# A change to a kernel

A Trainium2 kernel in raw Bass. Each change is traced through the code before it is run; then its result is given, and at the end why.

## The kernel

This version passes the check below.

~~~python
from contextlib import ExitStack
import concourse.bass as bass
from concourse import mybir
def conditional_residual_mlps(
    nc: bass.Bass,
    x: bass.AP,
    language: bass.AP,
    kind: bass.AP,
    W1: bass.AP,
    b1: bass.AP,
    W2: bass.AP,
    b2: bass.AP,
    gamma: bass.AP,
    beta: bass.AP,
    expert_wi: bass.AP,
    expert_wo: bass.AP,
    share_wi: bass.AP,
    share_wo: bass.AP,
    gate_vecs: bass.AP,
    gate_w1: bass.AP,
    gate_w2: bass.AP,
    out: bass.AP,
):
    f32 = mybir.dt.float32
    f32r = mybir.dt.float32r
    i32 = mybir.dt.int32
    ALU = mybir.AluOpType
    ACT = mybir.ActivationFunctionType
    AX = mybir.AxisListType
    B, S, D = x.shape
    L, _, A = W1.shape
    E, _, F = expert_wi.shape
    SH = share_wi.shape[0]
    T = gate_vecs.shape[0]
    G = SH + 1
    P = 128
    HB = P // A
    NH = B // HB
    HT = HB * S
    FC = F // P
    M = SH + E
    EPS = 1e-5
    assert S == P and D == P and HT == 512 and E == T + 1 and NH == 2 and FC == 4
    ALL, PARTS = None, (0, 1)
    EXTRA, BASE, PR = 2, B, B // 2
    SLOTS = EXTRA + BASE
    RUNS = ([("shared", 0, m, ALL) for m in range(SH)]
            + [("extra", x) for x in range(EXTRA)] + [("base", k) for k in range(BASE)]
            + [("shared", 1, m, part) for part in PARTS for m in range(SH)])
    SETS, RING = SH + SLOTS, M - SH
    UNITS = [(r, c) for r in range(len(RUNS)) for c in range(FC)]
    FIRST_SLOT, END_SLOT = SH, SH + SLOTS
    LAST = len(RUNS) - 1
    GATE_RUN = LAST - SH
    WARM, WARM_A = 8, 2
    NBUF = 3
    AHEAD = NBUF - 1
    PAIR = 2
    PAIRS = B // PAIR
    GATES = [END_SLOT * FC + 5, (GATE_RUN + 1) * FC + 1]
    BY_POOL = (0, 1)
    LAST_BY_ACT = (HB, HB + 1)
    MIXTURE_AT = [[(4 + i, i % G, b) for b in (2, 3) for i in range(G * (b - 2), G * (b - 1))],
                  [(4, 0, HB), (5, 0, HB + 1), (6, 1, HB), (7, 1, HB + 1), (9, 2, HB), (10, 2, HB + 1)]]
    HIGH_AT = {3: [(2, 0)], 4: [(2, 1)], 7: [(3, 0)], 8: [(3, 1)], 9: [(4, 0)], 10: [(4, 1)], 11: [(5, 0)], 12: [(5, 1)]}
    for w in range(SH + 3, SETS):
        HIGH_AT.update({(w - 3) * FC + 1: [(w, 0)], (w - 3) * FC + 3: [(w, 1)]})
    RESULTS = {16: 1, 18: 0}
    ctx = ExitStack()
    with ctx:
        def sb(name, shape, dt=f32):
            return ctx.enter_context(nc.sbuf_tensor(name, shape, dt))
        def sem(name):
            return ctx.enter_context(nc.semaphore(name))
        x_in = sb("x_in", [P, B, D])
        lang_p = sb("lang_p", [P, B], i32)
        kind_p = sb("kind_p", [P, B], i32)
        W1s = sb("W1s", [P, B, A])
        W2s = sb("W2s", [P, NH, D])
        b1_l = sb("b1_l", [L, HB, A])
        par_l = sb("par_l", [L, 3, D])
        gv = sb("gv", [P, T, E])
        gw1 = sb("gw1", [P, G, D])
        gw2 = sb("gw2", [P, G])
        w_raw = sb("w_raw", [P, 2, M, F])
        ident = sb("ident", [P, P])
        ones = sb("ones", [P, P])
        lang_no = sb("lang_no", [L, 1])
        one = sb("one", [1, 2])
        lang_f = sb("lang_f", [L, B])
        onehot = sb("onehot", [L, B])
        cols_c = sb("cols_c", [P, 3, B])
        warm = sb("warm", [P, HT], mybir.dt.bfloat16)
        xT = sb("xT", [P, B * S])
        hbd = sb("hbd", [P, NH, HT])
        xT_beta = sb("xT_beta", [P, B * S])
        z = sb("z", [P, B, D])
        stats = sb("stats", [P, B, 6])
        mv = sb("mv", [P, B, 2])
        minus_half = sb("minus_half", [P, PAIR])
        ve = sb("ve", [P, B])
        rstd = sb("rstd", [P, B])
        x1T = sb("x1T", [P, B * S])
        x1hl = sb("x1hl", [P, B, 2, S], f32r)
        xs = sb("xs", [P, B, 2, S], f32r)
        xe = sb("xe", [P, EXTRA, 2, S], f32r)
        wh = sb("wh", [P, 2, M, F], f32r)
        wl = sb("wl", [P, 2, M, F], f32r)
        hh = sb("hh", [P, NBUF, HT], f32r)
        hl = sb("hl", [P, NBUF, HT], f32r)
        mix = sb("mix", [P, G, B * S])
        gq = sb("gq", [P, T, E])
        gm = sb("gm", [P, T])
        gs = sb("gs", [P, T])
        kind_f = sb("kind_f", [P, B])
        seq_no = sb("seq_no", [P, B])
        key = sb("key", [P, B])
        sq = sb("sq", [P, B, B])
        sq2 = sb("sq2", [P, B, B])
        rank = sb("rank", [P, B])
        ts = sb("ts", [P, PR, 2])
        pd = sb("pd", [P, PR])
        tri = sb("tri", [P, PR, PR])
        before = sb("before", [P, PR])
        xr = sb("xr", [P, EXTRA, PR])
        xm = sb("xm", [P, EXTRA, PR])
        xu = sb("xu", [P, EXTRA, PR])
        xw = sb("xw", [P, EXTRA, PR])
        N_TAB = 2 * B + 2 * EXTRA
        tab = sb("tab", [P, N_TAB])
        tab_i = sb("tab_i", [P, N_TAB], i32)
        code = sb("code", [P, 2 * B + EXTRA * PR])
        picked = sb("picked", [P, 2 * T, 2 * B + EXTRA * PR])
        wslot = sb("wslot", [P, 2 * B + EXTRA * PR])
        es = sb("es", [P, B, S])
        ex = sb("ex", [P, EXTRA, S])
        gprod = sb("gprod", [P, NH, HB, G])
        gmax = sb("gmax", [P, NH, HB])
        ge = sb("ge", [P, NH, HB, G])
        gsum = sb("gsum", [P, NH, HB])
        grec = sb("grec", [P, NH, HB])
        g = sb("g", [P, NH, HB, G])
        prod = sb("prod", [P, G, S])
        prod2 = sb("prod2", [P, G // 2, S])
        prod1 = sb("prod1", [P, PAIR, S])
        comb = sb("comb", [P, B, S])
        last = sb("last", [P, HB, S])
        o_sb = sb("o_sb", [P, B, D])
        bank = [ctx.enter_context(nc.psum_tensor(f"bank{n}", [P, 512], f32)) for n in range(8)]
        h_ps = bank[0:NBUF]
        b1_ps = bank[1]
        cols_ps = bank[0]
        acc = bank[3:5]
        xt_ps = [bank[5], bank[3]]
        w1_ps = bank[6]
        y_ps = [bank[7], bank[5]]
        zt_ps = [bank[1:3], [bank[6], bank[5]]]
        gh_ps = bank[6]
        gl_ps = gh_ps[:, P:]
        last_acc = bank[7]
        t_ps = [bank[5], bank[5], bank[0], bank[1]]
        s_lang, s_kind, s_b1in, s_par, s_gv, s_gate = (
            sem(n) for n in ("s_lang", "s_kind", "s_b1in", "s_par", "s_gv", "s_gate"))
        s_x = [sem(f"s_x_half{h}") for h in range(NH)]
        s_w1 = [sem(f"s_w1_half{h}") for h in range(NH)]
        s_w2 = [sem(f"s_w2_half{h}") for h in range(NH)]
        s_wi = [sem(f"s_wi{w}") for w in range(SETS)]
        s_wo = [sem(f"s_wo{w}") for w in range(SETS)]
        s_ident = sem("s_ident")
        s_gb = sem("s_gb")
        s_ones = sem("s_ones")
        s_langno = sem("s_langno")
        s_zero = sem("s_zero")
        s_onehot = sem("s_onehot")
        s_warm = sem("s_warm")
        s_one = sem("s_one")
        s_cols = sem("s_cols")
        s_colsc = sem("s_colsc")
        s_xt = sem("s_xt")
        s_xtc = sem("s_xtc")
        s_h0 = sem("s_h0")
        s_h0a = [sem(f"s_h0a{h}") for h in range(NH)]
        s_y = sem("s_y")
        s_xb = sem("s_xb")
        s_stat = sem("s_stat")
        s_mv = sem("s_mv")
        s_rstd = sem("s_rstd")
        s_z = sem("s_z")
        s_zt = sem("s_zt")
        s_x1 = sem("s_x1")
        s_x1h = sem("s_x1h")
        s_x1l = sem("s_x1l")
        s_wh = [sem(f"s_wh{w}") for w in range(SETS)]
        s_wl = [sem(f"s_wl{w}") for w in range(SETS)]
        s_mm1 = sem("s_mm1")
        s_hh = sem("s_hh")
        s_hl = sem("s_hl")
        s_mm2 = sem("s_mm2")
        s_out = sem("s_out")
        s_gvq = sem("s_gvq")
        s_gve = sem("s_gve")
        s_gvp = sem("s_gvp")
        s_seqno = sem("s_seqno")
        s_tab = sem("s_tab")
        s_wslot = sem("s_wslot")
        s_xs = [sem(f"s_xs_pair{p}") for p in range(PR)]
        s_xe = sem("s_xe")
        s_es_base = sem("s_es_base")
        s_es = sem("s_es")
        s_ret = sem("s_ret")
        s_ga = sem("s_ga")
        s_gp = sem("s_gp")
        s_gl = sem("s_gl")
        s_gd = sem("s_gd")
        s_ge = sem("s_ge")
        s_g = sem("s_g")
        s_comb = sem("s_comb")
        s_ot = sem("s_ot")
        s_o = sem("s_o")
        s_store = sem("s_store")
        s_last = sem("s_last")
        s_part = sem("s_part")
        s_dve = sem("s_dve")
        s_pool = sem("s_pool")
        def half(h):
            return slice(h * HB, (h + 1) * HB)
        def cols(h):
            return slice(h * HT, (h + 1) * HT)
        def seq(b):
            return slice(b * S, (b + 1) * S)
        def pair(n):
            return slice(n * PAIR * S, (n + 1) * PAIR * S)
        def on_all(row):
            return row.rearrange("(a b) -> a b", a=1).to_broadcast([P, B])
        READS = [2 if run[0] == "base" else 1 for run in RUNS]
        def reads_until(r):
            return sum(READS[:r + 1])
        def set_of(r):
            return RUNS[r][2] if RUNS[r][0] == "shared" else r - FIRST_SLOT + SH
        def buf(w):
            return w if w < SH else SH + (w - SH) % RING
        def freed(w):
            return (FIRST_SLOT + w - SH - RING + 1) * FC
        def tokens(row, part):
            if part is ALL:
                return row
            n = S // len(PARTS)
            return row.rearrange("p (s t) -> p s t", t=S)[:, :, part * n:(part + 1) * n]
        def packed(row, r):
            run = RUNS[r]
            if run[0] == "shared":
                return row if run[3] is ALL else row[:, 0:HT // len(PARTS)].rearrange("p (s t) -> p s t", s=HB)
            return row[:, 0:S] if run[0] == "extra" else row[:, 0:2 * S].rearrange("p (s t) -> p s t", s=2)
        def x_of(r, lo):
            run = RUNS[r]
            if run[0] == "extra":
                return xe[:, run[1], lo, :]
            if run[0] == "base":
                return xs[:, run[1] // 2 * 2:run[1] // 2 * 2 + 2, lo, :]
            _, h, m, part = run
            n = S // len(PARTS)
            return x1hl[:, half(h), lo, slice(0, S) if part is ALL else slice(part * n, (part + 1) * n)]
        def acc_of(r):
            if RUNS[r][0] != "shared":
                return packed(acc[r % 2][:, :], r)
            _, h, m, part = RUNS[r]
            return tokens((last_acc if part is not ALL and m == SH - 1 else acc[r % 2])[:, :], part)
        results = list(RESULTS.values()) + list(range(len(RESULTS), PAIRS))
        block = ctx.enter_context(nc.Block())
        def load_adapters(engine, h, js):
            langs = []
            for j in js:
                lang = engine.value_load(lang_p[0:1, h * HB + j:h * HB + j + 1], min_val=0, max_val=L - 1)
                engine.dma_start(W1s[:, h * HB + j, :],
                                 W1[bass.ds(lang, 1), :, :].rearrange("l d a -> (l d) a")).then_inc(s_w1[h], 16)
                langs.append(lang)
            for j, lang in zip(js, langs):
                engine.dma_start(W2s[A * j:A * j + A, h, :],
                                 W2[bass.ds(lang, 1), :, :].rearrange("l a d -> (l a) d")).then_inc(s_w2[h], 16)
        @block.sync
        def _(sp):
            sp.dma_start(lang_p[:, :], on_all(language)).then_inc(s_lang, 16)
            sp.dma_start(x_in[:, half(0), :], x[half(0), :, :].rearrange("b s d -> s b d")).then_inc(s_x[0], 16)
            sp.dma_start(kind_p[:, :], on_all(kind)).then_inc(s_kind, 16)
            def load_wi(w, src):
                if w >= SH + RING:
                    sp.wait_ge(s_wl[w - RING], 2)
                sp.dma_start(w_raw[:, 0, buf(w), :], src).then_inc(s_wi[w], 16)
            def load_wo(w, src):
                sp.dma_start(w_raw[:, 1, buf(w), :].rearrange("p (c d) -> p c d", d=D),
                             src.rearrange("(c p) d -> p c d", p=P)).then_inc(s_wo[w], 16)
            def table(n, top):
                return sp.value_load(tab_i[0:1, n:n + 1], min_val=0, max_val=top)
            def load_slot(k):
                e = table(2 * B + k if k < EXTRA else B + k - EXTRA, E - 1)
                load_wi(SH + k, expert_wi[bass.ds(e, 1), :, :].rearrange("e d f -> (e d) f"))
                load_wo(SH + k, expert_wo[bass.ds(e, 1), :, :].rearrange("e f d -> (e f) d"))
            def put_back(p, order):
                sp.wait_ge(s_es, p + 1)
                for i in range(2):
                    sp.dma_start(mix[:, 0, :].rearrange("p (b s) -> p b s", s=S)[:, bass.ds(order[2 * p + i], 1), :],
                                 es[:, 2 * p + i:2 * p + i + 1, :]).then_inc(s_ret, 16)
            load_wi(0, share_wi[0, :, :])
            sp.wait_ge(s_lang, 16)
            load_adapters(sp, 0, (0, 1))
            load_adapters(sp, 1, range(HB))
            load_wo(0, share_wo[0, :, :])
            for m in range(1, SH):
                load_wi(m, share_wi[m, :, :])
                load_wo(m, share_wo[m, :, :])
            sp.wait_ge(s_tab, 1)
            order = [table(n, B - 1) for n in range(B)]
            sp.wait_ge(s_tab, 2)
            extras = [table(2 * B + EXTRA + k, B - 1) for k in range(EXTRA)]
            for k in range(RING):
                load_slot(k)
            sp.dma_start(gw1[:, :, :], gate_w1.rearrange("(i p) d -> p i d", p=P)).then_inc(s_gate, 16)
            sp.dma_start(gw2[:, :], gate_w2).then_inc(s_gate, 16)
            sp.wait_ge(s_x1h, PAIRS)
            sp.wait_ge(s_x1l, PAIRS)
            for k, b in enumerate(extras):
                sp.dma_start(xe[:, k:k + 1, :, :].bitcast(f32), x1hl[:, :, :, :].bitcast(f32)[:, bass.ds(b, 1), :, :]).then_inc(s_xe, 16)
            for n, b in enumerate(order):
                sp.dma_start(xs[:, n:n + 1, :, :].bitcast(f32), x1hl[:, :, :, :].bitcast(f32)[:, bass.ds(b, 1), :, :]).then_inc(s_xs[n // 2], 16)
            for k in range(RING, SLOTS):
                load_slot(k)
            for p in range(PR):
                put_back(p, order)
            for i, n in enumerate(list(RESULTS.values()) + list(range(len(RESULTS), PAIRS))):
                b = slice(n * PAIR, (n + 1) * PAIR)
                sp.wait_ge(s_o, i + 1)
                sp.dma_start(out[b, :, :].rearrange("b s d -> s b d"), o_sb[:, b, :]).then_inc(s_store, 16)
            sp.wait_ge(s_store, 16 * PAIRS)
        @block.gpsimd
        def _(pool):
            chain = [0]
            def link(ins):
                chain[0] += 1
                ins.then_inc(s_pool, 1)
                pool.wait_ge(s_pool, chain[0])
            nc.gpsimd.iota(lang_no[:, :], pattern=[[0, 1]], base=0, channel_multiplier=1,
                           allow_small_or_imprecise_dtypes=True).then_inc(s_langno, 1)
            nc.gpsimd.iota(seq_no[:, :], pattern=[[1, B]], base=0, channel_multiplier=0,
                           allow_small_or_imprecise_dtypes=True).then_inc(s_seqno, 1)
            link(nc.gpsimd.memset(ident[:, :], 0.0))
            nc.gpsimd.affine_select(out=ident[:, :], in_=ident[:, :], compare_op=ALU.not_equal, fill=1.0,
                                    base=0, pattern=[[-1, P]], channel_multiplier=1).then_inc(s_ident, 1)
            pool.dma_start(par_l[:, 1, :], gamma).then_inc(s_gb, 16)
            pool.dma_start(par_l[:, 2, :], beta).then_inc(s_gb, 16)
            pool.dma_start(gv[:, :, :].rearrange("p t e -> p (t e)"),
                           gate_vecs.rearrange("(o t) e -> o (t e)", o=1).to_broadcast([P, T * E])).then_inc(s_gv, 16)
            link(nc.gpsimd.memset(minus_half[:, :], -0.5))
            def inverse_deviation(n):
                pool.wait_ge(s_mv, PAIR * (n + 1))
                b = slice(n * PAIR, (n + 1) * PAIR)
                link(nc.gpsimd.tensor_scalar(ve[:, b], mv[:, b, 1], EPS, None, ALU.add))
                nc.gpsimd.tensor_tensor(rstd[:, b], ve[:, b], minus_half[:, :], ALU.pow).then_inc(s_rstd, 1)
            def weights_low(w, ks=(0, 1)):
                for k in ks:
                    pool.wait_ge(s_wh[w], k + 1)
                    nc.gpsimd.tensor_tensor(wl[:, k, buf(w), :], w_raw[:, k, buf(w), :],
                                            wh[:, k, buf(w), :].bitcast(f32), ALU.subtract).then_inc(s_wl[w], 1)
            inverse_deviation(0)
            inverse_deviation(1)
            inverse_deviation(2)
            inverse_deviation(3)
            weights_low(1, (1,))
            weights_low(2)
            for w in range(SH, SETS):
                weights_low(w)
            pool.wait_ge(s_g, 1)
            for b in BY_POOL:
                link(nc.gpsimd.tensor_tensor(prod[:, :, :], mix[:, :, seq(b)],
                                             g[:, 0, b, :].unsqueeze(2).to_broadcast([P, G, S]), ALU.mult))
                link(nc.gpsimd.tensor_tensor(prod2[:, :, :], prod[:, 0:2, :], prod[:, 2:4, :], ALU.add))
                link(nc.gpsimd.tensor_tensor(prod1[:, 0, :], prod2[:, 0, :], prod2[:, 1, :], ALU.add))
                nc.gpsimd.tensor_tensor(comb[:, b, :], prod1[:, 0, :], x1T[:, seq(b)], ALU.add).then_inc(s_part, 1)
            pool.wait_ge(s_g, 2)
            n, b, j = PAIRS - 1, slice(B - PAIR, B), slice(HB - PAIR, HB)
            pool.wait_ge(s_out, reads_until(LAST - 2))
            link(nc.gpsimd.tensor_tensor(prod[:, :, :].rearrange("p (i b) s -> p i b s", i=2),
                                         mix[:, 0:2, pair(n)].rearrange("p i (b s) -> p i b s", s=S),
                                         g[:, 1, j, 0:2].rearrange("p b i -> p i b").unsqueeze(3)
                                         .to_broadcast([P, 2, PAIR, S]), ALU.mult))
            link(nc.gpsimd.tensor_tensor(prod2[:, :, :], prod[:, 0:2, :], prod[:, 2:4, :], ALU.add))
            link(nc.gpsimd.tensor_tensor(prod1[:, :, :], prod2[:, :, :],
                                         x1T[:, pair(n)].rearrange("p (b s) -> p b s", s=S), ALU.add))
            pool.wait_ge(s_out, reads_until(LAST - 1))
            link(nc.gpsimd.tensor_tensor(prod[:, 0:2, :], mix[:, 2, pair(n)].rearrange("p (b s) -> p b s", s=S),
                                         g[:, 1, j, 2:3].to_broadcast([P, PAIR, S]), ALU.mult))
            nc.gpsimd.tensor_tensor(comb[:, b, :], prod1[:, :, :], prod[:, 0:2, :], ALU.add).then_inc(s_part, 1)
        @block.scalar
        def _(act):
            act.wait_ge(s_one, 1)
            nc.scalar.activation(one[:, 1:2], one[:, 0:1], ACT.Exp)
            act.dma_start(b1_l[:, :, :], b1.rearrange("l (r a) -> l r a", r=1).to_broadcast([L, HB, A])).then_inc(s_b1in, 16)
            act.dma_start(par_l[:, 0, :], b2).then_inc(s_par, 16)
            act.wait_ge(s_lang, 16)
            load_adapters(act, 0, (2, 3))
            act.dma_start(x_in[:, half(1), :], x[half(1), :, :].rearrange("b s d -> s b d")).then_inc(s_x[1], 16)
            def add_beta(h, js=range(HB)):
                act.wait_ge(s_colsc, 2)
                act.wait_ge(s_xtc, h + 1)
                for b in (h * HB + j for j in js):
                    nc.scalar.activation(xT_beta[:, seq(b)], xT[:, seq(b)], ACT.Identity,
                                         bias=cols_c[:, 2, b:b + 1]).then_inc(s_xb, 1)
            def adapter_relu(h, js):
                act.wait_ge(s_h0, h + 1)
                act.wait_ge(s_colsc, 1)
                act.wait_ge(s_zero, 1)
                for j in js:
                    rows = slice(A * j, A * j + A)
                    nc.scalar.activation(hbd[rows, h, seq(j)], w1_ps[rows, seq(j)], ACT.Relu,
                                         bias=cols_c[rows, 0, h * HB + j:h * HB + j + 1]).then_inc(s_h0a[h], 1)
            def x1_high(n):
                act.wait_ge(s_x1, n + 1)
                nc.scalar.activation(x1hl[:, n * PAIR:(n + 1) * PAIR, 0, :],
                                     x1T[:, pair(n)].rearrange("p (b s) -> p b s", s=S), ACT.Copy).then_inc(s_x1h, 1)
            def weights_high(w, k):
                act.wait_ge((s_wi, s_wo)[k][w], 16)
                if w >= SH + RING:
                    act.wait_ge(s_mm2, freed(w))
                nc.scalar.activation(wh[:, k, buf(w), :], w_raw[:, k, buf(w), :], ACT.Copy).then_inc(s_wh[w], 1)
            def hidden_high(u):
                act.wait_ge(s_mm1, u + 1)
                if u >= NBUF:
                    act.wait_ge(s_mm2, u - NBUF + 1)
                r = UNITS[u][0]
                nc.scalar.activation(packed(hh[:, u % NBUF, :], r), packed(h_ps[u % NBUF][:, :], r),
                                     ACT.Relu).then_inc(s_hh, 1)
            def shared_output(r):
                _, h, m, part = RUNS[r]
                act.wait_ge(s_mm2, (r + 1) * FC)
                act.wait_ge(s_out, reads_until(r - 1)) if r else None
                dst, src = tokens(mix[:, 1 + m, cols(h)], part), acc_of(r)
                if r == GATE_RUN:
                    dst, src = dst[:, :, 0], src[:, :, 0]
                nc.scalar.activation(dst, src, ACT.Copy).then_inc(s_out, 1)
            def gate_exp(h):
                act.wait_ge(s_gd, h + 1)
                nc.scalar.activation(ge[:, h, :, :], ge[:, h, :, :], ACT.Exp).then_inc(s_ge, 1)
            def last_term(b):
                nc.scalar.activation(last[:, b - HB, :], last_acc[:, seq(b - HB)], ACT.Copy,
                                     scale=g[:, 1, b - HB, G - 1:G]).then_inc(s_last, 1)
            def result(n):
                act.wait_ge(s_ot, results.index(n) + 1)
                nc.scalar.activation(o_sb[:, n * PAIR:(n + 1) * PAIR, :].rearrange("p b d -> p (b d)"),
                                     t_ps[n][:, 0:PAIR * S], ACT.Copy).then_inc(s_o, 1)
            weights_high(0, 0)
            adapter_relu(0, (0, 1))
            add_beta(0)
            act.wait_ge(s_gvq, 1)
            nc.scalar.activation(gq[:, :, :], gq[:, :, :], ACT.Exp).then_inc(s_gve, 1)
            act.wait_ge(s_xt, 2)
            nc.scalar.activation(xT[:, cols(1)], xt_ps[1][:, :], ACT.Copy).then_inc(s_xtc, 1)
            adapter_relu(1, range(HB))
            x1_high(0)
            x1_high(1)
            weights_high(0, 1)
            weights_high(1, 0)
            for u, (r, c) in enumerate(UNITS):
                hidden_high(u)
                if u == 0:
                    weights_high(1, 1)
                if u in (2, 3):
                    add_beta(1, (2 * u - 4, 2 * u - 3))
                if u in (5, 6):
                    x1_high(u - 3)
                for w, k in HIGH_AT.get(u, ()):
                    weights_high(w, k)
                if r and RUNS[r - 1][0] == "shared" and c == (2 if r <= FIRST_SLOT else 1):
                    shared_output(r - 1)
                for h in range(NH):
                    if u == GATES[h] + 3:
                        gate_exp(h)
                if u - GATES[0] in RESULTS:
                    result(RESULTS[u - GATES[0]])
            act.wait_ge(s_g, 2)
            act.wait_ge(s_mm2, len(UNITS))
            for b in LAST_BY_ACT:
                last_term(b)
            result(2)
        @block.vector
        def _(dve):
            chain = [0]
            def link(ins):
                chain[0] += 1
                ins.then_inc(s_dve, 1)
                dve.wait_ge(s_dve, chain[0])
            nc.vector.memset(warm[:, :], 0.0).then_inc(s_warm, 1)
            nc.vector.memset(one[:, 0:1], 1.0).then_inc(s_one, 1)
            nc.vector.memset(hbd[:, :, :], 0.0).then_inc(s_zero, 1)
            nc.vector.memset(ones[:, :], 1.0).then_inc(s_ones, 1)
            dve.wait_ge(s_lang, 16)
            link(nc.vector.tensor_copy(lang_f[:, :], lang_p[0:L, :]))
            dve.wait_ge(s_langno, 1)
            nc.vector.tensor_scalar(onehot[:, :], lang_f[:, :], lang_no[:, :], None, ALU.is_equal).then_inc(s_onehot, 1)
            def tt(dst, a, b, op):
                link(nc.vector.tensor_tensor(dst, a, b, op))
            def stt(dst, a, scalar, b, op0, op1):
                link(nc.vector.scalar_tensor_tensor(out=dst, in0=a, scalar=scalar, in1=b, op0=op0, op1=op1))
            def total(dst, src):
                link(nc.vector.tensor_reduce(dst, src, AX.X, ALU.add))
            def across(v, n):
                return v.unsqueeze(1).to_broadcast([P, n, v.shape[1]])
            def down(v, n):
                return v.unsqueeze(2).to_broadcast([P, v.shape[1], n])
            no_p, no_x = seq_no[:, 0:PR], seq_no[:, 0:EXTRA]
            lower, upper = ts[:, :, 0], ts[:, :, 1]
            t_order, t_base = tab[:, 0:B], tab[:, B:2 * B]
            t_extra, t_extra_seq = tab[:, 2 * B:2 * B + EXTRA], tab[:, 2 * B + EXTRA:]
            def sort_by_type():
                dve.wait_ge(s_kind, 16)
                dve.wait_ge(s_seqno, 1)
                link(nc.vector.tensor_copy(kind_f[:, :], kind_p[:, :]))
                stt(key[:, :], kind_f[:, :], float(B), seq_no[:, :], ALU.mult, ALU.add)
                tt(sq[:, :, :], across(key[:, :], B), down(key[:, :], B), ALU.is_lt)
                total(rank[:, :], sq[:, :, :])
                tt(sq[:, :, :], across(rank[:, :], B), down(seq_no[:, :], B), ALU.is_equal)
                tt(sq2[:, :, :], sq[:, :, :], across(seq_no[:, :], B), ALU.mult)
                total(t_order, sq2[:, :, :])
                tt(sq[:, :, :], sq[:, :, :], across(kind_f[:, :], B), ALU.mult)
                total(ts[:, :, :].rearrange("p n i -> p (n i)"), sq[:, :, :])
                nc.vector.tensor_copy(tab_i[:, 0:B], t_order).then_inc(s_tab, 1)
            def slot_tables():
                tt(t_base.rearrange("p (n i) -> p n i", i=2), down(lower, 2), across(seq_no[:, 0:2], PR), ALU.add)
                tt(pd[:, :], upper, lower, ALU.subtract)
                tt(tri[:, :, :], across(no_p, PR), down(no_p, PR), ALU.is_lt)
                tt(tri[:, :, :], tri[:, :, :], across(pd[:, :], PR), ALU.mult)
                total(before[:, :], tri[:, :, :])
                tt(xr[:, :, :], down(no_x, PR), across(before[:, :], EXTRA), ALU.subtract)
            def extra_tables():
                tt(xm[:, :, :], xr[:, :, :], across(pd[:, :], EXTRA), ALU.is_lt)
                stt(xm[:, :, :], xr[:, :, :], 0.0, xm[:, :, :], ALU.is_ge, ALU.mult)
                stt(xu[:, :, :], xr[:, :, :], 2.0, across(lower, EXTRA), ALU.add, ALU.add)
                tt(xw[:, :, :], xu[:, :, :], xm[:, :, :], ALU.mult)
                total(t_extra, xw[:, :, :])
            def extra_tables_2():
                tt(xw[:, :, :], xm[:, :, :], across(t_order.rearrange("p (n i) -> p n i", i=2)[:, :, 1], EXTRA), ALU.mult)
                total(t_extra_seq, xw[:, :, :])
                nc.vector.tensor_copy(tab_i[:, B:], tab[:, B:]).then_inc(s_tab, 1)
            def slot_weights():
                base, extra = code[:, 0:2 * B], code[:, 2 * B:]
                for e in range(2):
                    stt(base.rearrange("p (n e j) -> p n e j", e=2, j=2)[:, :, e, :], ts[:, :, :], float(E),
                        down(t_base.rearrange("p (n e) -> p n e", e=2)[:, :, e], 2), ALU.mult, ALU.add)
                stt(extra.rearrange("p (x n) -> p x n", n=PR), across(upper, EXTRA), float(E), xu[:, :, :],
                    ALU.mult, ALU.add)
            def slot_weights_2():
                dve.wait_ge(s_gvp, 1)
                for t in range(T):
                    for k in range(2):
                        ins = nc.vector.tensor_scalar(picked[:, 2 * t + k, :], code[:, :], float(t * E + t + k),
                                                      gq[:, t, t + k:t + k + 1], ALU.is_equal, ALU.mult)
                link(ins)
                total(wslot[:, :], picked[:, :, :].rearrange("p n c -> p c n"))
                nc.vector.tensor_tensor(wslot[:, 2 * B:], wslot[:, 2 * B:], xm[:, :, :].rearrange("p x n -> p (x n)"),
                                        ALU.mult).then_inc(s_wslot, 1)
            def adapter_relu(h, js):
                dve.wait_ge(s_h0, h + 1)
                dve.wait_ge(s_zero, 1)
                for j in js:
                    rows = slice(A * j, A * j + A)
                    nc.vector.tensor_scalar(hbd[rows, h, seq(j)], w1_ps[rows, seq(j)],
                                            cols_c[rows, 0, h * HB + j:h * HB + j + 1], 0.0, ALU.add,
                                            ALU.max).then_inc(s_h0a[h], 1)
            def norm_stats(n):
                h = n // 2
                dve.wait_ge(s_y, h + 1)
                for b in range(n * PAIR, (n + 1) * PAIR):
                    nc.vector.bn_stats(stats[:, b, :], y_ps[h][:, seq(b - h * HB)]).then_inc(s_stat, 1)
                for b in range(n * PAIR, (n + 1) * PAIR):
                    dve.wait_ge(s_stat, b + 1)
                    nc.vector.bn_aggr(mv[:, b, :], stats[:, b, :]).then_inc(s_mv, 1)
            def norm_apply(n):
                h = n // 2
                dve.wait_ge(s_rstd, n + 1)
                for b in range(n * PAIR, (n + 1) * PAIR):
                    dve.wait_ge(s_mv, b + 1)
                    nc.vector.tensor_scalar(z[:, b, :], y_ps[h][:, seq(b - h * HB)], mv[:, b, 0:1], rstd[:, b:b + 1],
                                            ALU.subtract, ALU.mult).then_inc(s_z, 1)
            def x1_transposed(n):
                h, k = divmod(n, 2)
                dve.wait_ge(s_zt, n + 1)
                dve.wait_ge(s_xb, PAIR * (n + 1))
                for i in range(PAIR):
                    b = n * PAIR + i
                    ins = nc.vector.scalar_tensor_tensor(out=x1T[:, seq(b)], in0=zt_ps[h][k][:, seq(i)],
                                                         scalar=cols_c[:, 1, b:b + 1], in1=xT_beta[:, seq(b)],
                                                         op0=ALU.mult, op1=ALU.add)
                ins.then_inc(s_x1, 1)
            def x1_low(n):
                dve.wait_ge(s_x1h, n + 1)
                b = slice(n * PAIR, (n + 1) * PAIR)
                nc.vector.tensor_tensor(x1hl[:, b, 1, :], x1T[:, pair(n)].rearrange("p (b s) -> p b s", s=S),
                                        x1hl[:, b, 0, :].bitcast(f32), ALU.subtract).then_inc(s_x1l, 1)
            def weights_low(m, k):
                dve.wait_ge(s_wh[m], k + 1)
                nc.vector.tensor_tensor(wl[:, k, m, :], w_raw[:, k, m, :], wh[:, k, m, :].bitcast(f32),
                                        ALU.subtract).then_inc(s_wl[m], 1)
            def hidden_low(u):
                dve.wait_ge(s_hh, u + 1)
                r = UNITS[u][0]
                nc.vector.scalar_tensor_tensor(out=packed(hl[:, u % NBUF, :], r),
                                               in0=packed(h_ps[u % NBUF][:, :], r), scalar=0.0,
                                               in1=packed(hh[:, u % NBUF, :].bitcast(f32), r), op0=ALU.max,
                                               op1=ALU.subtract).then_inc(s_hl, 1)
            def slot_output(r):
                dve.wait_ge(s_mm2, (r + 1) * FC)
                dve.wait_ge(s_out, reads_until(r - 1))
                kind_of, k = RUNS[r]
                if kind_of == "extra":
                    nc.vector.tensor_copy(ex[:, k, :], acc_of(r)).then_inc(s_out, 1)
                    return
                dve.wait_ge(s_wslot, 1)
                p, i = divmod(k, 2)
                for j in range(2):
                    w, src, dst = wslot[:, 4 * p + 2 * i + j:4 * p + 2 * i + j + 1], acc_of(r)[:, j, :], es[:, 2 * p + j, :]
                    if i == 0:
                        ins = nc.vector.tensor_scalar(dst, src, w, None, ALU.mult)
                    else:
                        ins = nc.vector.scalar_tensor_tensor(out=dst, in0=src, scalar=w, in1=dst, op0=ALU.mult,
                                                             op1=ALU.add)
                    ins.then_inc(s_out, 1)
            def extra_output(p, x):
                if x == 0:
                    dve.wait_ge(s_out, reads_until(FIRST_SLOT + EXTRA + 2 * p + 1))
                else:
                    dve.wait_ge(s_es_base, p + 1)
                n, dst = 2 * B + x * PR + p, es[:, 2 * p + 1, :]
                ins = nc.vector.scalar_tensor_tensor(out=dst, in0=ex[:, x, :], scalar=wslot[:, n:n + 1],
                                                     in1=dst, op0=ALU.mult, op1=ALU.add)
                ins.then_inc(s_es_base if x < EXTRA - 1 else s_es, 1)
            def gate_products(h):
                dve.wait_ge(s_ga, h + 1)
                nc.vector.scalar_tensor_tensor(out=gprod[:, h, :, :],
                                               in0=gh_ps[:, 0:HB].unsqueeze(2).to_broadcast([P, HB, G]), scalar=0.0,
                                               in1=gw2[:, :].unsqueeze(1).to_broadcast([P, HB, G]), op0=ALU.max,
                                               op1=ALU.mult).then_inc(s_gp, 1)
            def gate_shift(h):
                dve.wait_ge(s_gl, h + 1)
                logits = gl_ps[:, 0:HB * G].rearrange("p (b g) -> p b g", g=G)
                link(nc.vector.tensor_reduce(gmax[:, h, :], logits, AX.X, ALU.max))
                nc.vector.tensor_tensor(ge[:, h, :, :], logits, gmax[:, h, :].unsqueeze(2).to_broadcast([P, HB, G]),
                                        ALU.subtract).then_inc(s_gd, 1)
            def gate_weights(h):
                dve.wait_ge(s_ge, h + 1)
                link(nc.vector.tensor_reduce(gsum[:, h, :], ge[:, h, :, :], AX.X, ALU.add))
                link(nc.vector.reciprocal(grec[:, h, :], gsum[:, h, :]))
                nc.vector.tensor_tensor(g[:, h, :, :], ge[:, h, :, :], grec[:, h, :].unsqueeze(2).to_broadcast([P, HB, G]),
                                        ALU.mult).then_inc(s_g, 1)
                dve.wait_ge(s_g, h + 1)
            done = {}
            def mixture_term(i, b):
                if b in done:
                    dve.wait_ge(s_dve, done[b])
                h, j = divmod(b, HB)
                ins = nc.vector.scalar_tensor_tensor(
                    out=comb[:, b, :], in0=mix[:, i, seq(b)] if h == 0 or i < G - 1 else last_acc[:, seq(j)],
                    scalar=g[:, h, j, i:i + 1], in1=comb[:, b, :] if i else x1T[:, seq(b)],
                    op0=ALU.mult, op1=ALU.add)
                if i == G - 1 or (i == G - 2 and b in LAST_BY_ACT):
                    ins.then_inc(s_comb, 1)
                else:
                    chain[0] += 1
                    ins.then_inc(s_dve, 1)
                    done[b] = chain[0]
            dve.wait_ge(s_cols, 1)
            nc.vector.tensor_copy(cols_c[:, 0, :], b1_ps[:, 0:B]).then_inc(s_colsc, 1)
            dve.wait_ge(s_xt, 1)
            nc.vector.tensor_copy(xT[:, cols(0)], xt_ps[0][:, :]).then_inc(s_xtc, 1)
            sort_by_type()
            dve.wait_ge(s_colsc, 1)
            adapter_relu(0, (2, 3))
            weights_low(0, 0)
            slot_tables()
            dve.wait_ge(s_cols, 2)
            nc.vector.tensor_copy(cols_c[:, 1:3, :].rearrange("p n b -> p (n b)"),
                                  cols_ps[:, 0:2 * B]).then_inc(s_colsc, 1)
            dve.wait_ge(s_gv, 16)
            link(nc.vector.tensor_scalar(gv[:, :, :], gv[:, :, :], 10.0, None, ALU.mult))
            link(nc.vector.tensor_reduce(gm[:, :], gv[:, :, :], AX.X, ALU.max))
            nc.vector.tensor_tensor(gq[:, :, :], gv[:, :, :], gm[:, :].unsqueeze(2).to_broadcast([P, T, E]),
                                    ALU.subtract).then_inc(s_gvq, 1)
            norm_stats(0)
            norm_stats(1)
            extra_tables()
            dve.wait_ge(s_colsc, 2)
            norm_apply(0)
            norm_apply(1)
            x1_transposed(0)
            x1_transposed(1)
            x1_low(0)
            x1_low(1)
            norm_stats(2)
            weights_low(0, 1)
            weights_low(1, 0)
            for u, (r, c) in enumerate(UNITS):
                hidden_low(u)
                if u == 0:
                    norm_stats(3)
                    extra_tables_2()
                if u in (1, 2):
                    norm_apply(u + 1)
                if u in (4, 5):
                    x1_transposed(u - 2)
                if u in (6, 7):
                    x1_low(u - 4)
                if u == 9:
                    dve.wait_ge(s_gve, 1)
                    link(nc.vector.tensor_reduce(gs[:, :], gq[:, :, :], AX.X, ALU.add))
                    link(nc.vector.reciprocal(gm[:, :], gs[:, :]))
                    nc.vector.tensor_tensor(gq[:, :, :], gq[:, :, :], gm[:, :].unsqueeze(2).to_broadcast([P, T, E]),
                                            ALU.mult).then_inc(s_gvp, 1)
                if u == 11:
                    slot_weights()
                if u == 13:
                    slot_weights_2()
                if r and RUNS[r - 1][0] != "shared" and c == 1:
                    slot_output(r - 1)
                if r and RUNS[r - 1][0] == "base" and RUNS[r - 1][1] % 2 and c > 1:
                    extra_output(RUNS[r - 1][1] // 2, c - 2)
                for h in range(NH):
                    if u == GATES[h] + 2:
                        gate_products(h)
                        gate_shift(h)
                    if u == GATES[h] + 3:
                        gate_weights(h)
                    for at, i, b in MIXTURE_AT[h]:
                        if u == GATES[h] + at:
                            if h and i and b == HB:
                                dve.wait_ge(s_out, reads_until(LAST - 3 + i))
                            mixture_term(i, b)
            dve.wait_ge(s_mm2, len(UNITS))
            dve.wait_ge(s_last, len(LAST_BY_ACT))
            dve.wait_ge(s_part, len(BY_POOL) + 1)
            for b in range(B - PAIR, B):
                mixture_term(G - 1, b)
            dve.wait_ge(s_ot, PAIRS)
            dve.wait_ge(s_o, PAIRS - 1)
            nc.vector.tensor_copy(o_sb[:, B - PAIR:B, :].rearrange("p b d -> p (b d)"),
                                  t_ps[PAIRS - 1][:, 0:PAIR * S]).then_inc(s_o, 1)
        @block.tensor
        def _(pe):
            def transpose_x(h):
                pe.wait_ge(s_x[h], 16)
                for j in range(HB):
                    mm = nc.tensor.transpose(xt_ps[h][:, seq(j)], x_in[:, h * HB + j, :], ident[:, :])
                mm.then_inc(s_xt, 1)
            def adapter_in(h):
                pe.wait_ge(s_xtc, h + 1)
                pe.wait_ge(s_w1[h], 16 * HB)
                if h:
                    pe.wait_ge(s_h0a[h - 1], HB)
                nc.tensor.matmul(w1_ps[:, :], W1s[:, half(h), :], xT[:, cols(h)],
                                 start=True, stop=True).then_inc(s_h0, 1)
            def residual(h):
                if h:
                    pe.wait_ge(s_xtc, 1)
                nc.tensor.matmul(y_ps[h][:, :], ident[:, :], x_in[:, half(h), :], start=True, stop=False,
                                 skip_group_check=True)
            def residual_bias(h):
                for j in range(HB):
                    nc.tensor.matmul(y_ps[h][:, seq(j)], onehot[:, h * HB + j:h * HB + j + 1].to_broadcast([L, P]),
                                     par_l[:, 0, :], start=False, stop=False, skip_group_check=True)
            def adapter_out(h):
                pe.wait_ge(s_w2[h], 16 * HB)
                pe.wait_ge(s_h0a[h], HB)
                for j in range(HB):
                    mm = nc.tensor.matmul(y_ps[h][:, seq(j)], hbd[:, h, seq(j)], W2s[:, h, :],
                                          start=False, stop=(j == HB - 1), skip_group_check=True)
                mm.then_inc(s_y, 1)
            def transpose_z(n):
                h, k = divmod(n, 2)
                pe.wait_ge(s_z, PAIR * (n + 1))
                if n == 2:
                    pe.wait_ge(s_h0a[1], HB)
                for i in range(PAIR):
                    mm = nc.tensor.transpose(zt_ps[h][k][:, seq(i)], z[:, n * PAIR + i, :], ident[:, :])
                mm.then_inc(s_zt, 1)
            def first_product(u):
                r, c = UNITS[u]
                run, w = RUNS[r], set_of(r)
                if c == 0 and r < END_SLOT:
                    pe.wait_ge(s_wh[w], 1)
                    pe.wait_ge(s_wl[w], 1)
                reads = c == 0 and {("shared", 0, 0, ALL): (s_x1h, PAIRS // 2), ("extra", 0): (s_xe, 16 * EXTRA),
                                    }.get(run)
                if reads:
                    pe.wait_ge(*reads)
                if c == 0 and run[0] == "base" and run[1] % 2 == 0:
                    pe.wait_ge(s_xs[run[1] // 2], 32)
                if u >= NBUF:
                    pe.wait_ge(s_hl, u - NBUF + 1)
                dst, chunk = packed(h_ps[u % NBUF][:, :], r), slice(c * P, (c + 1) * P)
                nc.tensor.matmul(dst, wh[:, 0, buf(w), chunk], x_of(r, 0), start=True, stop=False)
                nc.tensor.matmul(dst, wl[:, 0, buf(w), chunk], x_of(r, 0), start=False, stop=False)
                if u == 0:
                    pe.wait_ge(s_x1l, PAIRS // 2)
                nc.tensor.matmul(dst, wh[:, 0, buf(w), chunk], x_of(r, 1), start=False, stop=True).then_inc(s_mm1, 1)
            def second_product(u):
                r, c = UNITS[u]
                w, dst, chunk = set_of(r), acc_of(r), slice(c * P, (c + 1) * P)
                hi, lo = (packed(v[:, u % NBUF, :], r) for v in (hh, hl))
                if c == 0 and r < END_SLOT:
                    pe.wait_ge(s_wh[w], 2)
                    pe.wait_ge(s_wl[w], 2)
                pe.wait_ge(s_hh, u + 1)
                if c == 0 and r >= 2:
                    pe.wait_ge(s_out, reads_until(r - 2))
                nc.tensor.matmul(dst, wh[:, 1, buf(w), chunk], hi, start=(c == 0), stop=False)
                nc.tensor.matmul(dst, wl[:, 1, buf(w), chunk], hi, start=False, stop=False)
                pe.wait_ge(s_hl, u + 1)
                nc.tensor.matmul(dst, wh[:, 1, buf(w), chunk], lo, start=False, stop=(c == FC - 1)).then_inc(s_mm2, 1)
            def gate_hidden(h):
                for i in range(G):
                    mm = nc.tensor.matmul(gh_ps[:, 0:HB], gw1[:, i, :], mix[:, i, cols(h)][:, 0:HT:S],
                                          start=(i == 0), stop=(i == G - 1))
                mm.then_inc(s_ga, 1)
            def gate_logits(h):
                pe.wait_ge(s_gp, h + 1)
                nc.tensor.matmul(gl_ps[:, 0:HB * G], ones[:, :], gprod[:, h, :, :].rearrange("p b g -> p (b g)"),
                                 start=True, stop=True).then_inc(s_gl, 1)
            def transpose_result(n):
                if n < PAIRS // 2 and results.index(n):
                    pe.wait_ge(s_o, results.index(n))
                for i in range(PAIR):
                    b, dst = n * PAIR + i, t_ps[n][:, seq(i)]
                    if b in BY_POOL:
                        pe.wait_ge(s_part, BY_POOL.index(b) + 1)
                    else:
                        pe.wait_ge(s_comb, b + 1 - len(BY_POOL))
                    if b in LAST_BY_ACT:
                        nc.tensor.matmul(dst, comb[:, b, :], ident[:, :], start=True, stop=False)
                        pe.wait_ge(s_last, b - HB + 1)
                        mm = nc.tensor.matmul(dst, last[:, b - HB, :], ident[:, :], start=False, stop=True)
                    else:
                        mm = nc.tensor.transpose(dst, comb[:, b, :], ident[:, :])
                mm.then_inc(s_ot, 1)
            def keep_warm(n):
                for _ in range(n):
                    nc.tensor.matmul(acc[1][:, :], warm[:, 0:P], warm[:, :], start=True, stop=True)
            pe.wait_ge(s_warm, 1)
            keep_warm(WARM)
            pe.wait_ge(s_ident, 1)
            pe.wait_ge(s_onehot, 1)
            pe.wait_ge(s_b1in, 16)
            nc.tensor.matmul(b1_ps[:, 0:B], b1_l[:, :, :].rearrange("l r a -> l (r a)"), onehot[:, :],
                             start=True, stop=True).then_inc(s_cols, 1)
            transpose_x(0)
            residual(0)
            adapter_in(0)
            pe.wait_ge(s_par, 16)
            residual_bias(0)
            pe.wait_ge(s_gb, 32)
            for n in (1, 2):
                mm = nc.tensor.matmul(cols_ps[:, (n - 1) * B:n * B], par_l[:, n, :], onehot[:, :],
                                      start=True, stop=True)
            mm.then_inc(s_cols, 1)
            keep_warm(WARM_A)
            adapter_out(0)
            transpose_x(1)
            residual(1)
            residual_bias(1)
            adapter_in(1)
            transpose_z(0)
            transpose_z(1)
            adapter_out(1)
            for u in range(AHEAD):
                first_product(u)
            for u, (r, c) in enumerate(UNITS):
                if u + AHEAD < len(UNITS):
                    first_product(u + AHEAD)
                for h in range(NH):
                    if u == GATES[h] + 1:
                        gate_logits(h)
                second_product(u)
                if u == 2:
                    transpose_z(2)
                    transpose_z(3)
                for h in range(NH):
                    if u == GATES[h]:
                        pe.wait_ge(s_out, reads_until((END_SLOT - 1, GATE_RUN)[h]))
                        if h == 0:
                            pe.wait_ge(s_gate, 32)
                            pe.wait_ge(s_ones, 1)
                            pe.wait_ge(s_ret, 16 * B)
                        gate_hidden(h)
                if u - GATES[0] in RESULTS:
                    transpose_result(RESULTS[u - GATES[0]])
            for n in range(PAIRS // 2, PAIRS):
                transpose_result(n)
_INS = ['x', 'itok_B_0_8', 'itok_B_0_2', 'L0_cond_W1', 'L0_cond_b1', 'L0_cond_W2', 'L0_cond_b2', 'L0_cond_gamma',
        'L0_cond_beta', 'L1_cond_expert_wi', 'L1_cond_expert_wo', 'L1_cond_share_wi', 'L1_cond_share_wo',
        'L1_cond_gate_vecs', 'L1_cond_gate_w1', 'L1_cond_gate_w2']
def kernel(**inputs):
    import numpy as _np
    import concourse.bacc as _bacc
    from concourse import mybir as _mybir
    from concourse.bass_utils import run_bass_kernel_spmd as _run
    nc = _bacc.Bacc("TRN2", target_bir_lowering=False, num_devices=1)
    arrays, args = {}, []
    for name in _INS:
        a = _np.ascontiguousarray(inputs[name])
        arrays[f"in_{name}_dram"] = a
        args.append(nc.dram_tensor(f"in_{name}_dram", a.shape, _mybir.dt.from_np(a.dtype), kind="ExternalInput").ap())
    shape = inputs['x'].shape
    args.append(nc.dram_tensor("out_0_dram", shape, _mybir.dt.from_np(_np.dtype('float32')),
                               kind="ExternalOutput").ap())
    conditional_residual_mlps(nc, *args)
    r = _run(nc, [arrays], core_ids=[0])
    return r.results[0]["out_0_dram"]
~~~

## The check

Each version is built for the chip and then run in the instruction-level simulator with its race detector on. The run must end, and the outputs must be finite and agree with the reference within bounds. A version can fail by a data race, a semaphore race, a deadlock, NaN or inf, wrong values, a read of memory that it has not written, or a refusal by the build. The simulator fills memory that was never written with NaN and refuses most reads of bytes that still belong to an earlier tile.

## Change 1, to the kernel above

~~~diff
--- before.py
+++ after.py
@@ -57,7 +57,7 @@
     AHEAD = NBUF - 1
     PAIR = 2
     PAIRS = B // PAIR
-    GATES = [END_SLOT * FC + 5, (GATE_RUN + 1) * FC + 1]
+    GATES = [END_SLOT * FC + 6, (GATE_RUN + 1) * FC + 1]
     BY_POOL = (0, 1)
     LAST_BY_ACT = (HB, HB + 1)
     MIXTURE_AT = [[(4 + i, i % G, b) for b in (2, 3) for i in range(G * (b - 2), G * (b - 1))],
@@ -65,7 +65,7 @@
     HIGH_AT = {3: [(2, 0)], 4: [(2, 1)], 7: [(3, 0)], 8: [(3, 1)], 9: [(4, 0)], 10: [(4, 1)], 11: [(5, 0)], 12: [(5, 1)]}
     for w in range(SH + 3, SETS):
         HIGH_AT.update({(w - 3) * FC + 1: [(w, 0)], (w - 3) * FC + 3: [(w, 1)]})
-    RESULTS = {16: 1, 18: 0}
+    RESULTS = {9: 0, 12: 1}
     ctx = ExitStack()
     with ctx:
         def sb(name, shape, dt=f32):
@@ -320,9 +320,13 @@
             sp.wait_ge(s_x1l, PAIRS)
             for k, b in enumerate(extras):
                 sp.dma_start(xe[:, k:k + 1, :, :].bitcast(f32), x1hl[:, :, :, :].bitcast(f32)[:, bass.ds(b, 1), :, :]).then_inc(s_xe, 16)
-            for n, b in enumerate(order):
-                sp.dma_start(xs[:, n:n + 1, :, :].bitcast(f32), x1hl[:, :, :, :].bitcast(f32)[:, bass.ds(b, 1), :, :]).then_inc(s_xs[n // 2], 16)
-            for k in range(RING, SLOTS):
+            for p in range(PR):
+                for n in (2 * p, 2 * p + 1):
+                    sp.dma_start(xs[:, n:n + 1, :, :].bitcast(f32),
+                                 x1hl[:, :, :, :].bitcast(f32)[:, bass.ds(order[n], 1), :, :]).then_inc(s_xs[p], 16)
+                if p:
+                    load_slot(RING + p - 1)
+            for k in range(RING + PR - 1, SLOTS):
                 load_slot(k)
             for p in range(PR):
                 put_back(p, order)
@@ -473,8 +477,8 @@
                 for h in range(NH):
                     if u == GATES[h] + 3:
                         gate_exp(h)
-                if u - GATES[0] in RESULTS:
-                    result(RESULTS[u - GATES[0]])
+                if u - AHEAD - GATES[0] in RESULTS:
+                    result(RESULTS[u - AHEAD - GATES[0]])
             act.wait_ge(s_g, 2)
             act.wait_ge(s_mm2, len(UNITS))
             for b in LAST_BY_ACT:
@@ -719,7 +723,8 @@
                 if r and RUNS[r - 1][0] != "shared" and c == 1:
                     slot_output(r - 1)
                 if r and RUNS[r - 1][0] == "base" and RUNS[r - 1][1] % 2 and c > 1:
-                    extra_output(RUNS[r - 1][1] // 2, c - 2)
+                    for x in (c - 2,) if r < END_SLOT else range(EXTRA) if c == 2 else ():
+                        extra_output(RUNS[r - 1][1] // 2, x)
                 for h in range(NH):
                     if u == GATES[h] + 2:
                         gate_products(h)
~~~

### Trace

1. The diff by hunk.
   - `GATES[0]` goes from `END_SLOT*FC+5` to `+6`. It moves the unit for gate 0 on PE, ACT and DVE, the `MIXTURE_AT[0]` terms, bank 6 and s_ga/s_gp/s_gl/s_gd/s_ge/s_g.
   - `RESULTS` becomes `{9: 0, 12: 1}`. It alters the order and units of `transpose_result`/`result`, bank 5, s_ot, s_o, o_sb and the store order.
   - Sync: the xs copies are grouped by pair, with `load_slot(RING+p-1)` after pairs 1..3. This touches xs, w_raw, s_xs, s_wi, s_wo and waits on s_wl.
   - ACT: `result` is shifted later by AHEAD units.
   - DVE: for r = 13, both `extra_output` calls run at c == 2. This touches es, s_es_base and s_es.

2. Constants. `prod[:, 2:4]` against shape G gives G = 4, so SH = 3. B = 8, HB = 4, PR = 4 and FC = 4. RING = M − SH = E. E is not printed as a number. With kind drawn from 0..2, T = 2 and E = 3, and `range(2)` in the picked table agrees. SLOTS = 10, SETS = 13, and there are 19 runs and 76 units. END_SLOT = 13, LAST = 18, GATE_RUN = 15. GATES was [57, 65] and is now [58, 65].

3. Sync loop. p=0 issues xs 0, 1. p=1 issues xs 2, 3, then `load_slot(3)`; p=2 issues xs 4, 5, then `load_slot(4)`; p=3 issues xs 6, 7, then `load_slot(5)`. `range(RING + PR - 1, SLOTS)` is 6..9. Slots 3..9 are each loaded once, and each s_xs[p] still gets 2×16 = 32.

4. Can sync now block forever before xs pair 2? `load_slot(3)` loads w = 6 and waits `s_wl[3] >= 2`. That is Pool's `weights_low(3)`, fed by `weights_high(3, k)` at ACT units 7 and 8, which belong to runs 1 and 2 and use no xs. `load_slot(4)` needs `weights_high(4, 1)` at unit 10. `load_slot(5)` needs `weights_high(5, 1)` at unit 12. Unit 12 is run 3 and waits on s_xe, whose copies are issued before this loop. The first xs use is run 5, unit 20. No cycle exists.

5. Is w_raw overwritten early? w = 6 reuses buffer 3. `s_wl[3] >= 2` means both Pool subtractions have finished, and each of those waited on `s_wh[3]`, so the ACT reads are over as well. The same wait stands for each later slot, so earlier issue does not weaken it. Registers: `order` was already live across every `load_slot`, so the peak number of live values does not rise.

6. DVE extra outputs. The expression parses as `(c-2,)` when r < 13, otherwise both x at c == 2, otherwise nothing. For r = 7, 9, 11 it is unchanged. For r = 13, unit 54 runs `extra_output(3, 0)` and then `(3, 1)`. Is es[:, 7] read before the first write lands? The first call waits `s_out >= reads_until(12)`, which unit 53's `slot_output(12)` completes. It increments s_es_base to 4, and the second call does `dve.wait_ge(s_es_base, p + 1)`, which is 4. That is a semaphore between the two instructions, as the Trainium skill's VectorE page requires for a same-engine read after write. The new local `x` in the DVE body hides the kernel argument, but nothing else there uses it.

7. Gate 0 at unit 58. PE waits s_out, s_gate and `s_ret` 128. Put-backs need s_es = 4, from DVE unit 54, which needs second products only to unit 51. At PE unit 59, `gate_logits(0)` waits s_gp from DVE unit 60. That needs `hidden_high(60)`: `first_product(60)` was issued in PE iteration 58, and s_mm2 >= 58 is met by second product 57. DVE's `gate_shift(0)` then waits s_gl, ACT unit 61 exponentiates, and DVE unit 61 produces g. In ACT unit 61, `shared_output(14)` needs s_mm2 60, which PE issues in iteration 59 after the logits. No loop forms.

8. Bank 6 is reused by `gate_hidden(1)` at PE unit 65. Could it meet DVE's read in `gate_shift(0)`? PE waits `s_out >= reads_until(15)`, supplied by ACT unit 65. ACT's `gate_exp(0)` at unit 61 waited s_gd, which that DVE read's last instruction increments. The gap is one unit shorter but is ordered.

9. Mixture terms for gate 0 run at units 62..69. b = 2 ends at 65 (s_comb 1) and b = 3 at 69 (s_comb 2). Gate 1's terms start at 69 and reach s_comb 3 at 74 and 4 at 75. `transpose_result` waits `b + 1 - 2`, so b = 2, 3, 4, 5 need 1, 2, 3, 4, and the order matches. Gate 1's chain at units 65..68 lies beside the terms, but `done[b]` still waits for the preceding term of the same b.

10. `results` is now [0, 1, 2, 3]. In PE iteration 67, `transpose_result(0)` has index 0, so there is no s_o wait; it waits s_part 1 and 2. Pool reaches those after s_g 1 (DVE unit 61) and its weight work, with no wait on later PE units. Can PE stall ACT meanwhile? `first_product(69)` and second product 67 were issued earlier in that iteration, so nothing that Pool needs sits behind it.

11. ACT unit 69: `shared_output(16)` needs s_mm2 68, satisfied in PE iteration 67. `result(0)` waits s_ot 1 and sets s_o 1. PE iteration 70 runs `transpose_result(1)`, waiting s_o 1 and s_comb 2. DVE unit 69 needs `hidden_high(69)`, which precedes `result(0)` and relies on first product 69. So both arrive.

12. ACT unit 72: `hidden_high(72)` uses first product 72, issued in iteration 70 ahead of the transpose. `result(1)` waits s_ot 2. DVE's unit 71 wait on `reads_until(16)` is met at ACT unit 69, and unit 74's on `reads_until(17)` at ACT unit 73, after iteration 71. Without AHEAD, ACT would sit earlier in the chain; with it, the waits point backwards.

13. Bank 5 holds both results. PE's second write waits s_o 1, so ACT's read is finished, and the PSUM collision rule is respected. Earlier users of bank 5 (transposed x, y, transposed z) were read by DVE unit 5, long before PE passes `s_hl` waits in the sixties. Banks 0 and 1 for results 2 and 3 are unchanged, behind second product 75's `s_hl`.

14. Stores: sync uses the same [0, 1, 2, 3] list with s_o 1, 2, 3, 4. ACT raises 1 to 3 in program order, and DVE raises 4 only after `s_o >= PAIRS - 1`. Each store therefore reads a finished o_sb pair.

15. Weighing. No fault was found. The riskiest new access is the bank 5 write by `transpose_result(1)` at unit 70, which is closed by `pe.wait_ge(s_o, results.index(n))`. The interleaved slot loads are closed by `s_wl[w - RING]`, which depends on no later xs pair. The values computed are the same operations in the same order, so the forecast is a pass.

Verdict before the run: it passes the check (chance of passing: 93 in 100).

### Result

The version passed the check.

## Why change 1 passed

A near version deadlocked:

~~~text
DeadlockException: Deadlock detected!
simulate(): machine quiescent with 6 timeline(s) still parked — deadlock:
  Core 0: ACT is stuck at I-1043 (Activation, kernel.py:451): s_ot (Sem215) is 2 and must be >= 3. Everything found on this core that adds to it has run; PE I-2355 (Matmult, kernel.py:842) is the last in program order.
  Core 0: DVE is stuck at I-1494 (EventSemaphore, just before kernel.py:745): s_ot (Sem215) is 2 and must be >= 4. Everything found on this core that adds to it has run; PE I-2355 (Matmult, kernel.py:842) is the last in program order.
[cut]
~~~

From that version to this one:

~~~diff
--- before.py
+++ after.py
@@ -58,5 +58,5 @@
     PAIR = 2
     PAIRS = B // PAIR
-    GATES = [END_SLOT * FC + 8, (GATE_RUN + 1) * FC + 1]
+    GATES = [END_SLOT * FC + 6, (GATE_RUN + 1) * FC + 1]
     BY_POOL = (0, 1)
     LAST_BY_ACT = (HB, HB + 1)
@@ -66,5 +66,5 @@
     for w in range(SH + 3, SETS):
         HIGH_AT.update({(w - 3) * FC + 1: [(w, 0)], (w - 3) * FC + 3: [(w, 1)]})
-    RESULTS = {16: 1, 18: 0}
+    RESULTS = {9: 0, 12: 1}
     ctx = ExitStack()
     with ctx:
@@ -478,6 +478,6 @@
                     if u == GATES[h] + 3:
                         gate_exp(h)
-                if u - GATES[0] in RESULTS:
-                    result(RESULTS[u - GATES[0]])
+                if u - AHEAD - GATES[0] in RESULTS:
+                    result(RESULTS[u - AHEAD - GATES[0]])
             act.wait_ge(s_g, 2)
             act.wait_ge(s_mm2, len(UNITS))
@@ -724,5 +724,6 @@
                     slot_output(r - 1)
                 if r and RUNS[r - 1][0] == "base" and RUNS[r - 1][1] % 2 and c > 1:
-                    extra_output(RUNS[r - 1][1] // 2, c - 2)
+                    for x in (c - 2,) if r < END_SLOT else range(EXTRA) if c == 2 else ():
+                        extra_output(RUNS[r - 1][1] // 2, x)
                 for h in range(NH):
                     if u == GATES[h] + 2:
~~~

The easiest place to break is the guard `if u - GATES[0] in RESULTS:`. It issues `transpose_result` only if the sum falls on a real unit. RUNS has 19 entries and FC is 4, so `u` runs 0 to 75, and an offset past the end is dropped silently.

With GATES[0] = 58, `RESULTS = {9: 0, 12: 1}` puts the transposes at PE units 67 and 70. The guard `u - AHEAD - GATES[0]` puts ACT's results at 69 and 72. All lie within 75, so s_ot gets four increments: two in the loop and two from the tail.

The near version had GATES[0] = 60 with `RESULTS = {16: 1, 18: 0}`, giving units 76 and 78. Neither exists, so only the tail's `transpose_result(2)` and `(3)` ran. That matches the message: s_ot is 2 and everything found that adds to it has run. ACT's `result(2)` waits for `results.index(n) + 1`, which is 3; DVE waits for PAIRS, which is 4.

The original 57 gave 73 and 75, the last unit, so that table had no room for a later gate. The rule comes from the code's loop bounds; the message confirms the missing increments. How the passing version behaves on a chip: not run.

The trace in hindsight. Steps 10 to 12 decided it, placing the result calls at units 67, 70, 69 and 72, under step 2's 76. No step asks whether an offset can pass unit 75, the near version's fault.

Step 2 is false: "T = 2 and E = 3". With RING 3, ACT unit 13 would wait for s_mm2 16, which needs `hidden_high(15)`; the passing kernel therefore implies RING at least 4. `range(2)` does not fix T, and E stays unprinted.

Hence step 3's "`load_slot(3)`", "`load_slot(4)`", "`load_slot(5)`" and "6..9" are false: with RING 4 they are slots 4, 5, 6 and 7..9. Steps 4 and 5's "w = 6" is then 7. Their waits on s_wl[3], [4] and [5] hold, since w - RING is SH + p - 1. The pass settles the reordered loads in the simulator only.

To carry over. When a loop-guarded call is keyed to a base unit plus a table offset, and either moves, recompute each sum against the loop's last unit and count the increments that the final waits expect.
